# A change to a kernel

A Trainium2 kernel in raw Bass. Each change is traced through the code before it is run; then its result is given, and at the end why.

## The inputs

From the reference program:

~~~python
kernel_name = 'mk_macaron_d4_jaxref_r8_8a83c4'
~~~

The reference program's inputs, by name, type and shape:

~~~text
L0_attn_x: float32 [8, 512, 128]
L0_attn_Wqkv: float32 [384, 128]
L0_attn_bqkv: float32 [384]
L0_attn_Wr: float32 [257, 8]
L0_attn_br: float32 [257]
L0_ffn_gate_w: float32 [8, 128]
L0_ffn_experts_gate_up: float32 [8, 352, 128]
L0_ffn_experts_down: float32 [8, 128, 176]
L0_ffn_shared_gate_w: float32 [352, 128]
L0_ffn_shared_up_w: float32 [352, 128]
L0_ffn_shared_down_w: float32 [128, 352]
L0_ffn_shared_expert_gate_w: float32 [1, 128]
L1_attn_Wq: float32 [128, 128]
L1_attn_Wk: float32 [128, 128]
L1_attn_Wv: float32 [128, 1024]
L1_attn_Wo: float32 [1024, 128]
L1_ffn_in_proj_w: float32 [384, 128]
L1_ffn_in_proj_b: float32 [384]
L1_ffn_out_w: float32 [128, 128]
L1_ffn_out_b: float32 [128]
L1_ffn_ln1_g: float32 [128]
L1_ffn_ln1_b: float32 [128]
L1_ffn_router_w: float32 [8, 128]
L1_ffn_router_b: float32 [8]
L1_ffn_w1: float32 [8, 128, 128]
L1_ffn_b1: float32 [8, 128]
L1_ffn_w2: float32 [8, 128, 128]
L1_ffn_b2: float32 [8, 128]
L1_ffn_ln2_g: float32 [128]
L1_ffn_ln2_b: float32 [128]
L2_attn_Wq: float32 [128, 128]
L2_attn_Wv: float32 [128, 128]
L2_attn_Wc: float32 [128, 128]
L2_attn_Wp1: float32 [128, 128]
L2_attn_Wp2: float32 [128, 128]
L2_attn_identity: float32 [128]
L2_ffn_router_w: float32 [8, 128]
L2_ffn_expert_fc: float32 [8, 128, 512]
L2_ffn_expert_proj: float32 [8, 128, 512]
L3_attn_Wq: float32 [16, 8, 128]
L3_attn_bq: float32 [16, 8]
L3_attn_Wk: float32 [16, 8, 128]
L3_attn_bk: float32 [16, 8]
L3_attn_Wv: float32 [16, 8, 128]
L3_attn_bv: float32 [16, 8]
L3_attn_Wo: float32 [128, 128]
L3_attn_bo: float32 [128]
L3_ffn_router_w: float32 [64, 128]
L3_ffn_w_gate: float32 [64, 128, 96]
L3_ffn_w_up: float32 [64, 128, 96]
L3_ffn_w_down: float32 [64, 96, 128]
L3_ffn_ws_gate_up: float32 [128, 192]
L3_ffn_ws_down: float32 [96, 128]
~~~

## The kernel

This version passes the check below. Parts that the changes do not touch are left out, as marked.

~~~python
import numpy as np
import concourse.bass as bass
from concourse import mybir
from contextlib import ExitStack
F32 = mybir.dt.float32
BF16 = mybir.dt.bfloat16
U32 = mybir.dt.uint32
I32 = mybir.dt.int32
ALU = mybir.AluOpType
ACT = mybir.ActivationFunctionType
AX = mybir.AxisListType
NB, T, D = 8, 512, 128
N = NB * T
# ... lines 14 to 16 left out
class PoolDmaCount:
    def __init__(self, sem, base):
        self.sem, self.base = sem, base
    def wait(self, eng, n):
        eng.wait_ge(self.sem, self.base + n)
# ... lines 22 to 30 left out
    def sb(self, name, shape, dt=F32):
        return self.ctx.enter_context(self.nc.sbuf_tensor(f"{self.name}_{name}", shape, dt))
    def ps(self, name, shape=(128, 512), dt=F32):
        return self.ctx.enter_context(self.nc.psum_tensor(f"{self.name}_{name}", list(shape), dt))
    def sem(self, name):
        s = self.ctx.enter_context(self.nc.semaphore(f"{self.name}_{name}"))
        self.sems.append(s)
        return s
# ... lines 39 to 58 left out
def load_tiles(eng, dst, dram, b, permuted, sem):
    v = token_rows(dram, permuted)
    for k in range(TILES):
        src = v[bass.ds(b * TILES + k, 1)]
# ... lines 63 to 66 left out
def store_tiles(eng, dram, src, b, permuted, sem):
    v = token_rows(dram, permuted)
    for k in range(TILES):
        dst = v[bass.ds(b * TILES + k, 1)]
# ... lines 71 to 76 left out
def prep(nc, name, W, src, xnt, xn=None, permuted=False, affine=None, route=None, eps=1e-5):
    with Stage(nc, name) as st:
# ... lines 79 to 86 left out
        ident = st.sb("ident", [128, 128])
        psY = [st.ps(f"psY{i}") for i in range(2)]
# ... lines 89 to 120 left out
        y_done = st.sem("y_done")
# ... lines 122 to 128 left out
        paced = st.sem("paced")
# ... lines 130 to 139 left out
        with nc.Block() as block:
            @block.sync
            def _(sp):
                sp.dma_start(ident[:], W["ident"]).then_inc(const_in, 16)
# ... lines 144 to 150 left out
                with sp.Fori(0, NB // 2) as i:
# ... lines 152 to 156 left out
            def _(pool):
                pool.memset(half[:], -0.5).then_inc(half_set, 1)
                pool.wait_ge(half_set, 1)
                with pool.Fori(0, NB // 2) as i:
                    for s in range(2):
# ... lines 162 to 164 left out
                        if xn is not None:
                            pool.wait_ge(y_done, b + 1)
# ... lines 167 to 170 left out
                if xn is not None:
                    for s in range(2):
                        y_stored[s].wait(pool, NB // 2 * 64)
            @block.vector
            def _(v):
                v.sem_inc(x_free, 2)
                v.wait_ge(const_in, 16 * NCONST)
                with v.Fori(0, NB // 2) as i:
                    STEPS = [0]
                    PER = 2 * (3 + (2 if affine else 0)) + (2 * route["steps"] if route else 0)
                    def link(ins):
# ... lines 182 to 184 left out
                        v.sem_inc(paced, 1)
                    for s in range(2):
# ... lines 187 to 194 left out
                        v.tensor_scalar(vare[:, s], mv[:, s, :, 1], eps, None, ALU.add).then_inc(var_done, 1)
                        v.wait_ge(rstd_done, b + 1)
                        if not affine:
                            v.wait_ge(yT_ready, b + 1)
                            if xn is not None:
                                y_stored[s].wait(v, i * 64)
# ... lines 201 to 205 left out
                        if affine:
# ... lines 207 to 210 left out
                            if xn is not None:
                                y_stored[s].wait(v, i * 64)
                            link(v.tensor_tensor(z[:, s], y[:, s], o, ALU.add))
                        v.sem_inc(y_done, 1)
# ... lines 215 to 218 left out
                        link(v.tensor_tensor(lg[:], L, rb[:].unsqueeze(1).to_broadcast([128, TILES, R]), ALU.add))
# ... lines 220 to 224 left out
                        link(v.tensor_reduce(sm[:], ex[:], AX.X, ALU.add))
# ... lines 226 to 234 left out
                        if kind == "top2":
                            v.tensor_tensor(m0[:], iota[:], bc(fi[:, :, 0], E), ALU.is_equal)
                            link(v.tensor_tensor(m1[:], iota[:], bc(fi[:, :, 1], E), ALU.is_equal))
                            link(v.tensor_tensor(m0[:], m0[:], m1[:], ALU.add))
                            v.tensor_tensor(gt[:, :, 0:E], m0[:], pr[:], ALU.mult)
                            link(v.tensor_scalar(sg[:], sg[:], 1.0, None, ALU.add))
# ... lines 241 to 259 left out
            def _(pe):
# ... lines 261 to 264 left out
                with pe.Fori(0, NB // 2) as i:
                    for s in range(2):
                        b = i * 2 + s
                        out = z if affine else y
                        pe.wait_ge(y_done, b + 1)
                        pe.wait_ge(yT_copied, b + 1)
                        for k in range(TILES):
                            ins = pe.transpose(psY[s][:, k * 128:(k + 1) * 128], out[:, s, k], ident[:])
                        ins.then_inc(yT_ready, 1)
                        if route:
# ... lines 275 to 282 left out
                            for k in range(TILES):
                                ins = pe.transpose(psG[s][0:G * R, k * 128:(k + 1) * 128], parts[:, s, k], ident[:])
                            ins.then_inc(gates_turned, 1)
            @block.scalar
            def _(a):
# ... lines 288 to 294 left out
                with a.Fori(0, NB // 2) as i:
                    for s in range(2):
# ... lines 297 to 301 left out
                        a.copy(yT[:, s], psY[s][:]).then_inc(yT_copied, 1)
                        a.wait_ge(yT_copied, b + 3)
                        a.dma_start(xnt[:, bass.ds(b * T, T)], yT[:, s]).then_inc(yT_stored[s], 16)
                        if route:
# ... lines 306 to 314 left out
                            a.dma_start(route["table"][0:G * R, bass.ds(b * T, T)], gT[:, s]).then_inc(gates_stored[s], 16)
# ... lines 316 to 324 left out
def moe(nc, name, W, kind, X, xnt, table, hn=None, permuted=False):
# ... lines 326 to 330 left out
    with Stage(nc, name) as st:
# ... lines 332 to 368 left out
        up_done = st.sem("up_done")
        act_done = st.sem("act_done")
        mid_done = st.sem("mid_done")
        down_done = st.sem("down_done")
# ... lines 373 to 377 left out
        paced = st.sem("paced")
# ... lines 379 to 383 left out
        with nc.Block() as block:
            @block.sync
            def _(sp):
# ... lines 387 to 396 left out
                with sp.Fori(0, NB // 2) as i:
                    for s in range(2):
                        b = i * 2 + s
                        sp.wait_ge(in_free, b + 1)
                        sp.dma_start(xT[:, s], xnt[:, bass.ds(b * T, T)]).then_inc(x_in[s], 16)
                        sp.dma_start(g32[:, s], table[0:GR, bass.ds(b * T, T)]).then_inc(x_in[s], 16)
# ... lines 403 to 407 left out
            def _(pool):
# ... lines 409 to 412 left out
                with pool.Fori(0, NB // 2) as i:
# ... lines 414 to 420 left out
                for s in range(2):
                    stored[s].wait(pool, 64 * (NB // 2))
            @block.tensor
            def _(pe):
                pe.sem_inc(in_free, 2)
                pe.sem_inc(down_done, 2)
                pe.wait_ge(const_in, 16 * NCON[kind])
                pe.wait_ge(sel_cast, 1)
                with pe.Fori(0, NB // 2) as i:
                    for s in range(2):
# ... lines 431 to 436 left out
                        def up(c):
                            m = rows[c]
                            if kind == "L2":
# ... lines 440 to 445 left out
                                pe.matmul(psG[c % 2][:], w1[:, c * 128:(c + 1) * 128], xm[:, c // 4 % 2],
                                          start=True, stop=True).then_inc(up_done, 1)
# ... lines 448 to 452 left out
                            rep(c, m).then_inc(up_done, 1)
                        def down(c):
# ... lines 455 to 462 left out
                            ins.then_inc(down_done, 1)
# ... lines 464 to 474 left out
            def _(a):
                with a.Fori(0, NB // 2) as i:
                    for s in range(2):
                        b = i * 2 + s
                        for c in range(C):
                            m = rows[c]
                            a.wait_ge(up_done, b * C + c + 1)
# ... lines 482 to 492 left out
            def _(v):
# ... lines 494 to 498 left out
                with v.Fori(0, NB // 2) as i:
                    STEPS = [0]
                    PER = 2 * {"L0": C, "L1": 6, "L2": 0}[kind]
                    def link(ins):
# ... lines 503 to 505 left out
                        v.sem_inc(paced, 1)
                    for s in range(2):
# ... lines 508 to 511 left out
                        for c in range(C):
                            m = rows[c]
                            if kind == "L2" and c % 4 == 0:
                                e = c // 4
                                v.wait_ge(rep_done, b * 8 + e + 1)
                                if e >= 2:
                                    v.wait_ge(up_done, b * C + 4 * (e - 1))
# ... lines 519 to 522 left out
                            v.wait_ge(down_done, b * C + c + 1)
# ... lines 524 to 532 left out
                        stored[s].wait(v, i * 64)
                        O = psO[s][:].rearrange("p (k d) -> p k d", k=TILES)
                        if kind != "L1":
                            v.scalar_tensor_tensor(out=xo[:, s], in0=O, scalar=0.5, in1=xt[:, s],
                                                   op0=ALU.mult, op1=ALU.add).then_inc(out_done, 1)
                        else:
                            link(v.tensor_tensor(y2[:], O, hx[:, s], ALU.add))
# ... lines 540 to 545 left out
                            v.tensor_scalar(vare[:], mv[:, :, 1], 1e-5, None, ALU.add).then_inc(var_done, 1)
# ... lines 547 to 552 left out
                            link(v.tensor_tensor(y2[:], y2[:], gb[:, 1:2, :].to_broadcast([128, TILES, D]), ALU.add))
                            v.scalar_tensor_tensor(out=xo[:, s], in0=y2[:], scalar=0.5, in1=xt[:, s],
                                                   op0=ALU.mult, op1=ALU.add).then_inc(out_done, 1)
# ... lines 556 to 559 left out
def attention(nc, name, W, kind, xnt, S, X, out):
    key = {"rel": "A0", "block": "A1", "causal": "A2", "plain": "A3"}[kind]
    DV = 64 if kind == "causal" else HD
    VW = HEADS * DV
# ... lines 564 to 566 left out
    added = kind != "plain"
# ... lines 568 to 572 left out
    with Stage(nc, name) as st:
        ident = st.sb("ident", [128, 128])
# ... lines 575 to 578 left out
        wv = st.sb("wv", [128, VW])
# ... lines 580 to 598 left out
        psT = [st.ps(f"psT{i}") for i in range(2)]
        psO = [st.ps("psO", [128, 512 * OB])] if wide else [st.ps(f"psO{i}") for i in range(2)]
        if added:
# ... lines 602 to 629 left out
        turned = st.sem("turned")
# ... lines 631 to 643 left out
        paced = st.sem("paced")
# ... lines 645 to 652 left out
        with nc.Block() as block:
            @block.sync
            def _(sp):
                def const(dst, src):
                    sp.dma_start(dst, src).then_inc(const_in, 16)
                const(ident[:], W["ident"])
# ... lines 659 to 662 left out
                const(wv[:], W[f"{key}_wv"])
# ... lines 664 to 675 left out
                with sp.Fori(0, NB // 2) as i:
                    for s in range(2):
                        b = i * 2 + s
                        sp.wait_ge(in_free, b + 1)
                        sp.dma_start(xT[:, s], xnt[:, bass.ds(b * T, T)]).then_inc(x_in[s], 16)
                        sp.wait_ge(res_free, b + 1)
                        load_tiles(sp, xt[:, s], X, b, False, res_in[s])
                        if kind == "rel":
                            for u in range(U):
# ... lines 685 to 690 left out
                                row = S["PR"][bass.ds(b * U + u, 1)]
# ... lines 692 to 694 left out
            def _(pool):
# ... lines 696 to 700 left out
                with pool.Fori(0, NB // 2) as i:
# ... lines 702 to 705 left out
                for s in range(2):
                    stored[s].wait(pool, 64 * (NB // 2))
            @block.tensor
            def _(pe):
                pe.sem_inc(in_free, 2)
                pe.wait_ge(const_in, 16 * NCN)
                with pe.Fori(0, NB // 2) as i:
                    for s in range(2):
                        b = i * 2 + s
                        pe.wait_ge(x_in[s], i * 16 + 16)
                        for j in range(QK + NV):
# ... lines 717 to 730 left out
                            else:
# ... lines 732 to 734 left out
                                ins = pe.matmul(psP[j % 2][:, 0:w], xT[:, s, k * 128:(k + 1) * 128],
                                                wv[:, c * 512:c * 512 + w], start=True, stop=True)
# ... lines 737 to 741 left out
                        def scores(u):
                            it, h = divmod(u, PERT)
                            if u >= 2:
                                if added:
# ... lines 746 to 766 left out
                        def turn(u):
# ... lines 768 to 771 left out
                            for j in range(width(it) // 128):
                                ins = pe.transpose(psT[u % 2][:, j * 128:(j + 1) * 128],
                                                   p[:, u % 3, j * 128:(j + 1) * 128], ident[:])
                            ins.then_inc(turned, 1)
# ... lines 776 to 800 left out
                        def turn_values(it):
# ... lines 802 to 804 left out
                            for m in range(4):
                                ins = pe.transpose(psP[1][:, m * 128:(m + 1) * 128], oU[:, it % 2, m * 128:(m + 1) * 128],
                                                   ident[:])
                            ins.then_inc(tile_turned, 1)
                        def turn_output(it):
                            n = b * TILES + it
                            pe.wait_ge(tile_scaled, n + 1 + 1)
                            for c in range(OT):
# ... lines 813 to 816 left out
                                ins = pe.transpose(psP[c // 4][:, c % 4 * 128:(c % 4 + 1) * 128],
                                                   o[:, it % 2, c * 128:(c + 1) * 128], ident[:])
# ... lines 819 to 840 left out
            def _(a):
                a.wait_ge(const_in, 16 * NCN)
                a.wait_ge(queries_zero, 1)
                with a.Fori(0, NB // 2) as i:
                    for s in range(2):
# ... lines 846 to 860 left out
                        for u in range(U):
                            it, h = divmod(u, PERT)
                            a.wait_ge(max_done, b * U + u + 1)
                            if u >= 3:
                                a.wait_ge(turned, b * U + u - 2)
                            src = t[:, u % 3] if added else psS[u % 2][:]
# ... lines 867 to 877 left out
            def _(v):
# ... lines 879 to 887 left out
                with v.Fori(0, NB // 2) as i:
# ... lines 889 to 894 left out
                    for s in range(2):
                        b = i * 2 + s
                        for j in (1, 3, 4, 5, 6, 7):
                            v.wait_ge(proj_done, b * (QK + NV) + j + 1)
                            m = j % 4
                            if j < 4:
                                for g in range(4):
                                    r = slice(32 * g, 32 * g + 32)
                                    ins = v.tensor_scalar(q[r, m, g], psP[1][r], bq[r, m:m + 1], None, ALU.add)
                                ins.then_inc(qk_copied, 1)
                            else:
                                v.tensor_scalar(k_[:, m], psP[j % 2][:], bk[:, m:m + 1], -(HD ** -0.5), ALU.add,
# ... lines 907 to 912 left out
                        if kind != "causal":
                            for n in range(NV):
                                j = QK + n
                                v.wait_ge(proj_done, b * (QK + NV) + j + 1)
                                v.tensor_tensor(va[:, n, :, 0:HD], psP[j % 2][:, 0:VW].rearrange("p (h d) -> p h d", h=HEADS),
                                                bv[:].rearrange("p (h d) -> p h d", h=HEADS), ALU.add).then_inc(v_copied, 1)
                        def lowest(u):
# ... lines 920 to 922 left out
                            if added and u >= 3:
# ... lines 924 to 928 left out
                            elif block_kind:
                                link(v.tensor_tensor(t[:, u % 3], psS[u % 2][:], mask[:], ALU.add))
# ... lines 931 to 933 left out
                            else:
# ... lines 935 to 939 left out
                                v.sem_inc(paced, 1)
                                v.tensor_tensor_reduce(out=t[:, u % 3, 0:L], in0=psS[u % 2][:, 0:L], in1=plus, scale=1.0,
                                                       scalar=3e38, op0=ALU.add, op1=ALU.min,
# ... lines 943 to 945 left out
                        def copy_turned(u):
                            it, h = divmod(u, PERT)
                            v.wait_ge(turned, b * U + u + 1)
                            v.tensor_copy(pT[:, u % 2, 0:width(it)], psT[u % 2][:, 0:width(it)]).then_inc(turned_copied, 1)
# ... lines 950 to 953 left out
                        def scale_tile(it):
# ... lines 955 to 964 left out
                            if kind == "rel":
                                v.wait_ge(res_in[s], i * 64 + 64)
                                stored[s].wait(v, i * 64)
                                v.wait_ge(tile_scaled, n + 1 + 1)
                                v.tensor_tensor(xo[:, s, it], o[:, it % 2], xt[:, s, it], ALU.add).then_inc(out_done, 1)
# ... lines 970 to 976 left out
                        def finish_tile(it):
# ... lines 978 to 980 left out
                            stored[s].wait(v, i * 64)
                            if kind == "causal":
                                v.tensor_tensor(xo[:, s, it], psP[0][:, 0:D], xt[:, s, it], ALU.add).then_inc(out_done, 1)
                            else:
                                link(v.tensor_tensor(xo[:, s, it], psP[0][:, 0:D], bo[:], ALU.add))
                                v.tensor_tensor(xo[:, s, it], xo[:, s, it], xt[:, s, it], ALU.add).then_inc(out_done, 1)
# ... lines 987 to 1005 left out
def polar(nc, name, W, PT):
    with Stage(nc, name) as st:
        ident = st.sb("ident", [128, 128])
# ... lines 1009 to 1036 left out
        with nc.Block() as block:
            @block.sync
            def _(sp):
                sp.dma_start(ident[:], W["ident"]).then_inc(const_in, 16)
# ... lines 1041 to 1055 left out
            def _(pe):
# ... lines 1057 to 1070 left out
                for first, count in ((0, GROW), (GROW, SETTLE)):
                    with pe.Fori(first, first + count) as i:
# ... lines 1073 to 1080 left out
            def _(v):
                v.wait_ge(const_in, 80)
                for m in range(2):
                    v.tensor_tensor(sq[:], w0[:, m, 0], w0[:, m, 0], ALU.mult).then_inc(dve, 1)
                    v.wait_ge(dve, 2 * m + 1)
                    v.tensor_reduce(rows[:, m:m + 1], sq[:], AX.X, ALU.add).then_inc(dve, 1)
# ... lines 1087 to 1091 left out
                v.tensor_scalar(aI[:, 0], ident[:], QUINTIC[0], None, ALU.mult).then_inc(dve, 1)
                v.tensor_scalar(aI[:, 1], ident[:], CUBIC[0], None, ALU.mult).then_inc(dve, 1)
                v.wait_ge(dve, 6)
                for ph, (first, count, (_, cb, cc)) in enumerate(((0, GROW, QUINTIC), (GROW, SETTLE, CUBIC))):
                    with v.Fori(first, first + count) as i:
# ... lines 1097 to 1100 left out
                        for m in range(2):
                            v.wait_ge(gram_copied, n + 1 + m)
                            v.scalar_tensor_tensor(out=c_[:, m], in0=a[:, m], scalar=cb, in1=aI[:, ph], op0=ALU.mult,
                                                   op1=ALU.add).then_inc(dve, 1)
                        for m in range(2):
                            v.wait_ge(square_ready, n + 1 + m)
                            v.wait_ge(dve, n + 6 + 1 + m)
                            v.scalar_tensor_tensor(out=b_[:, m], in0=psA[m][:, 1], scalar=cc, in1=c_[:, m], op0=ALU.mult,
                                                   op1=ALU.add).then_inc(poly_ready, 1)
# ... lines 1110 to 1112 left out
def scan_attention(nc, name, W, xnt, X, PT):
    LEVELS = 9
    size = [513] + [256 >> k for k in range(LEVELS)]
    with Stage(nc, name) as st:
        wq = st.sb("wq", [128, 128])
        wv = st.sb("wv", [128, 128])
# ... lines 1119 to 1137 left out
        psY = [st.ps(f"psY{i}") for i in range(2)]
        combines = []
        def add(left, right, out, m, need):
            nb = min(NB, max(1, T // m))
            for b0 in range(0, NB, nb):
                combines.append((left[:, b0:b0 + nb], right[:, b0:b0 + nb], out[:, b0:b0 + nb], nb, m, need))
        for k in range(LEVELS):
# ... lines 1145 to 1147 left out
            add(lev[k][:, :, 0:2 * m:2], lev[k][:, :, 1:2 * m:2], out, m, need)
        DOWN = len(combines)
        for k in range(LEVELS - 1, -1, -1):
# ... lines 1151 to 1156 left out
            add(res[:, :, l0:l0 + 2 * w * (m - 1) + 1:2 * w], lev[k][:, :, 2:2 * m + 1:2],
# ... lines 1158 to 1181 left out
        with nc.Block() as block:
            @block.sync
            def _(sp):
                sp.dma_start(wq[:], W["S_wq"]).then_inc(const_in, 16)
                sp.dma_start(wv[:], W["S_wv"]).then_inc(const_in, 16)
# ... lines 1187 to 1191 left out
                with sp.Fori(0, NB // 2) as i:
                    for s in range(2):
                        b = i * 2 + s
                        sp.wait_ge(in_free, b + 1)
                        sp.dma_start(xT[:, s], xnt[:, bass.ds(b * T, T)]).then_inc(x_in[s], 16)
                with sp.Fori(0, NB // 2) as i:
# ... lines 1198 to 1202 left out
            def _(pool):
                pool.memset(eps[:], 1e-8).then_inc(eps_set, 1)
                with pool.Fori(0, NB // 2) as i:
# ... lines 1206 to 1209 left out
                for s in range(2):
                    stored[s].wait(pool, 64 * (NB // 2))
            @block.tensor
            def _(pe):
# ... lines 1214 to 1217 left out
                with pe.Fori(0, NB // 2) as i:
                    for s in range(2):
# ... lines 1220 to 1224 left out
                        pe.matmul(psP[1][:], wv[:], xT[:, s], start=True, stop=True).then_inc(v_ready, 1)
# ... lines 1226 to 1251 left out
                with pe.Fori(0, NB // 2) as i:
                    for s in range(2):
# ... lines 1254 to 1256 left out
                        for k in range(TILES):
                            ins = pe.matmul(psY[s][:, k * D:(k + 1) * D], g[:, s, k * 128:(k + 1) * 128], wc[:],
# ... lines 1259 to 1261 left out
            def _(a):
                a.wait_ge(eps_set, 1)
                with a.Fori(0, NB) as b:
                    a.wait_ge(q_ready, b + 1)
                    a.copy(seq[:, bass.ds(b, 1), 1:513], psP[0][:].unsqueeze(1)).then_inc(q_copied, 1)
# ... lines 1267 to 1277 left out
            def _(v):
# ... lines 1279 to 1281 left out
                with v.Fori(0, NB) as b:
                    v.wait_ge(v_ready, b + 1)
                    v.tensor_copy(val[:, bass.ds(b, 1), :], psP[1][:].unsqueeze(1)).then_inc(v_copied, 1)
# ... lines 1285 to 1299 left out
                with v.Fori(0, NB // 2) as i:
                    for s in range(2):
                        b = i * 2 + s
                        v.tensor_tensor(g[:, s].unsqueeze(1), res[:, bass.ds(b, 1), 1:513], val[:, bass.ds(b, 1), :],
# ... lines 1304 to 1306 left out
                        stored[s].wait(v, i * 64)
                        v.tensor_tensor(xo[:, s], psY[s][:].rearrange("p (k d) -> p k d", k=TILES), xt[:, s],
                                        ALU.add).then_inc(out_done, 1)
                        v.wait_ge(out_done, b + 1)
                        v.sem_inc(out_free, 1)
EX, FX, CAP = 64, 96, 64
ROWX = D + EX
def route64(nc, name, W, xnt, XW, X, SLOT):
    with Stage(nc, name) as st:
        ident = st.sb("ident", [128, 128])
        wr = st.sb("wr", [128, EX])
        wsg = st.sb("wsg", [128, 2 * FX])
        wsd = st.sb("wsd", [FX, D])
        ramp = st.sb("ramp", [EX, N])
        slot_no = st.sb("slot_no", [EX, CAP])
# ... lines 1322 to 1324 left out
        lg = st.sb("lg", [128, TILES, EX])
        mx = st.sb("mx", [128, TILES])
        ex = st.sb("ex", [128, TILES, EX])
        sm = st.sb("sm", [128, TILES])
        ri = st.sb("ri", [128, TILES])
        pr = st.sb("pr", [128, TILES, EX])
        left = st.sb("left", [128, TILES, EX])
        v8 = st.sb("v8", [128, TILES, 8])
        mk = st.sb("mk", [128, 2, TILES, EX])
        wt = st.sb("wt", [128, 2, TILES, EX])
        sg = st.sb("sg", [FX, T])
        h = st.sb("h", [FX, T])
        order = [st.sb(f"order{j}", [EX, N]) for j in range(2)]
        top = st.sb("top", [EX, CAP])
        none = st.sb("none", [EX, CAP])
        tok = st.sb("tok", [EX, CAP])
        toki = st.sb("toki", [EX, CAP], I32)
# ... lines 1342 to 1364 left out
        paced = st.sem("paced")
        slots_done = st.sem("slots_done")
        slots_stored = st.sem("slots_stored")
        with nc.Block() as block:
            @block.sync
            def _(sp):
                for dst, src in ((ident, "ident"), (wr, "L3_router"), (wsg, "L3_wsg"), (wsd, "L3_wsd"), (ramp, "L3_ramp")):
                    sp.dma_start(dst[:], W[src]).then_inc(const_in, 16)
                sp.dma_start(slot_no[:], W["iota8"][0:EX, 0:CAP]).then_inc(const_in, 16)
                sp.dma_start(X[N:N + CAP], W["zero_rows"][:, 0:D]).then_inc(const_in, 16)
                sp.dma_start(XW[N:N + CAP], W["zero_rows"]).then_inc(const_in, 16)
                with sp.Fori(0, NB // 2) as i:
                    for s in range(2):
                        b = i * 2 + s
                        sp.wait_ge(in_free, b + 1)
                        sp.dma_start(xT[:, s], xnt[:, bass.ds(b * T, T)]).then_inc(x_in[s], 16)
# ... lines 1381 to 1386 left out
            def _(pool):
                wide = XW[0:N, D:ROWX].rearrange("(g p) c -> g p c", p=128)
                with pool.Fori(0, NB // 2) as i:
                    for s in range(2):
                        b = i * 2 + s
                        pool.wait_ge(chosen, b + 1)
                        for k in range(TILES):
                            pool.dma_start(wide[bass.ds(b * TILES + k, 1)].rearrange("o p c -> (o p) c"),
# ... lines 1395 to 1397 left out
                for s in range(2):
                    stored[s].wait(pool, 64 * (NB // 2))
                    w_stored[s].wait(pool, 64 * (NB // 2))
            @block.tensor
            def _(pe):
                pe.wait_ge(const_in, 128)
                with pe.Fori(0, NB // 2) as i:
                    for s in range(2):
# ... lines 1406 to 1408 left out
                        for k in range(TILES):
                            ins = pe.matmul(psL[:, k * EX:(k + 1) * EX], xT[:, s, k * 128:(k + 1) * 128], wr[:], start=True,
                                            stop=True)
                        ins.then_inc(logits_ready, 1)
                        pe.matmul(psG[0:FX], wsg[:, 0:FX], xT[:, s], start=True, stop=True)
                        pe.matmul(psU[0:FX], wsg[:, FX:2 * FX], xT[:, s], start=True, stop=True).then_inc(shared_ready, 1)
# ... lines 1415 to 1420 left out
                        pe.sem_inc(paced, 1)
                        for k in range(TILES):
                            ins = pe.transpose(psM[0:EX, k * 128:(k + 1) * 128], mk[:, s, k], ident[:])
                        ins.then_inc(choice_turned, 1)
            @block.scalar
            def _(a):
                with a.Fori(0, NB // 2) as i:
                    for s in range(2):
                        b = i * 2 + s
                        a.wait_ge(shifted, b + 1)
                        a.activation(ex[:], lg[:], ACT.Exp).then_inc(exps_done, 1)
                        a.wait_ge(shared_ready, b + 1)
                        a.activation(sg[:], psG[0:FX], ACT.Silu).then_inc(silu_done, 1)
            @block.vector
            def _(v):
                v.sem_inc(in_free, 2)
                v.sem_inc(out_done, 1)
                v.sem_inc(choice_turned, 1)
                v.wait_ge(const_in, 128)
                with v.Fori(0, NB // 2) as i:
                    STEPS = [0]
                    PER = 2 * 9
                    def link(ins):
                        STEPS[0] += 1
                        ins.then_inc(dve, 1)
                        v.wait_ge(dve, i * PER + STEPS[0])
                        v.sem_inc(paced, 1)
                    for s in range(2):
                        b = i * 2 + s
                        v.wait_ge(logits_ready, b + 1)
                        L = psL[:, 0:TILES * EX].rearrange("p (k e) -> p k e", k=TILES)
                        link(v.tensor_reduce(mx[:], L, AX.X, ALU.max))
                        v.tensor_tensor(lg[:], L, bc(mx[:], EX), ALU.subtract).then_inc(shifted, 1)
                        v.wait_ge(exps_done, b + 1)
                        link(v.tensor_reduce(sm[:], ex[:], AX.X, ALU.add))
                        link(v.reciprocal(ri[:], sm[:]))
                        link(v.tensor_tensor(pr[:], ex[:], bc(ri[:], EX), ALU.mult))
                        for k in range(TILES):
                            ins = v.max(v8[:, k], pr[:, k])
                        link(ins)
                        for k in range(TILES):
                            ins = v.match_replace(left[:, k], v8[:, k], pr[:, k], -1.0)
                        v.tensor_reduce(sm[:], v8[:], AX.X, ALU.add)
                        link(ins)
                        v.wait_ge(choice_turned, b + 1)
                        w_stored[s].wait(v, i * 64)
                        link(v.tensor_scalar(mk[:, s], left[:], 0.0, None, ALU.is_lt))
                        link(v.reciprocal(ri[:], sm[:]))
                        link(v.tensor_tensor(left[:], pr[:], mk[:, s], ALU.mult))
                        v.tensor_tensor(wt[:, s], left[:], bc(ri[:], EX), ALU.mult).then_inc(chosen, 1)
                        v.wait_ge(silu_done, b + 1)
                        v.tensor_tensor(h[:], sg[:], psU[0:FX], ALU.mult).then_inc(h_done, 1)
                        v.wait_ge(choice_turned, b + 1 + 1)
                        v.tensor_tensor(order[0][:, bass.ds(b * T, T)], psM[0:EX], ramp[:, bass.ds(b * T, T)],
                                        ALU.mult).then_inc(choice_kept, 1)
                        v.wait_ge(shared_out, b + 1)
                        v.wait_ge(res_in[s], i * 64 + 64)
                        stored[s].wait(v, i * 64)
                        v.scalar_tensor_tensor(out=xo[:, s], in0=psO[:].rearrange("p (k d) -> p k d", k=TILES), scalar=0.5,
                                               in1=xt[:, s], op0=ALU.mult, op1=ALU.add).then_inc(out_done, 1)
                        v.wait_ge(out_done, b + 1 + 1)
                        v.wait_ge(choice_kept, b + 1)
                        v.sem_inc(in_free, 1)
                assert STEPS[0] == PER, (STEPS[0], PER)
                done = PER * (NB // 2)
                for c in range(CAP // 8):
                    part = top[:, 8 * c:8 * c + 8]
                    v.max(part, order[c % 2][:]).then_inc(dve, 1)
                    v.wait_ge(dve, done + 2 * c + 1)
                    v.match_replace(order[1 - c % 2][:], part, order[c % 2][:], 0.0).then_inc(dve, 1)
                    v.wait_ge(dve, done + 2 * c + 2)
                done += 2 * (CAP // 8)
                v.tensor_scalar(none[:], top[:], 0.0, None, ALU.is_equal).then_inc(dve, 1)
                v.wait_ge(dve, done + 1)
                v.tensor_tensor(none[:], none[:], slot_no[:], ALU.mult).then_inc(dve, 1)
                v.wait_ge(dve, done + 2)
                v.tensor_tensor(tok[:], none[:], top[:], ALU.subtract).then_inc(dve, 1)
                v.wait_ge(dve, done + 3)
                v.tensor_scalar(toki[:], tok[:], float(N), None, ALU.add).then_inc(slots_done, 1)
def experts64(nc, name, W, XW, X, SLOT):
# ... lines 1501 to 1510 stand in the diff
        y = st.sb("y", [CAP, 4, D])
        psT = [st.ps(f"psT{s}") for s in range(2)]
        psH = [st.ps(f"psH{s}") for s in range(2)]
# ... lines 1514 to 1520 stand in the diff
        up_done = st.sem("up_done")
        silu_done = st.sem("silu_done")
        h_done = st.sem("h_done")
        down_done = st.sem("down_done")
# ... lines 1525 to 1530 stand in the diff
            def _(sp):
                sp.dma_start(ident[:], W["ident"]).then_inc(const_in, 16)
# ... lines 1533 to 1567 stand in the diff
                pe.wait_ge(const_in, 16)
                with pe.Fori(0, EX // 4) as i:
                    for s in range(4):
                        e = i * 4 + s
# ... lines 1572 to 1584 stand in the diff
                    for s in range(4):
                        e = i * 4 + s
                        a.wait_ge(up_done, e + 1)
# ... lines 1588 to 1608 stand in the diff
def skewed(row, base, n):
    full = row.rearrange("o n -> (o n)")
    sub = full[base:base + 128 * (RW - 1)].rearrange("(p w) -> p w", w=RW - 1)
    return sub[:, 0:n]
def relative(nc, name, W, xnt, PR):
    U = TILES * HEADS
    with Stage(nc, name) as st:
        wq = st.sb("wq", [128, 4, 128])
        bq = st.sb("bq", [128, 4])
        wrel = st.sb("wrel", [128, 4, RW + 1])
        xT = st.sb("xT", [128, 2, T])
        q = st.sb("q", [128, 4, T])
        rp = st.sb("rp", [128, 4, RW])
        psP = [st.ps(f"psP{i}") for i in range(2)]
        psR = [st.ps(f"psR{i}") for i in range(4)]
        const_in = st.sem("const_in")
        x_in = [st.sem(f"x_in{s}") for s in range(2)]
        in_free = st.sem("in_free")
        proj_done = st.sem("proj_done")
        q_copied = st.sem("q_copied")
        rel_ready = st.sem("rel_ready")
        rel_copied = st.sem("rel_copied")
        rel_stored = [st.sem(f"rel_stored{j}") for j in range(4)]
        with nc.Block() as block:
            @block.sync
            def _(sp):
                sp.dma_start(wq[:].rearrange("p a b -> p (a b)"), W["A0_wq"]).then_inc(const_in, 16)
                sp.dma_start(bq[:], W["A0_bq"]).then_inc(const_in, 16)
                sp.dma_start(wrel[:], W["A0_wrel"].rearrange("p (g w) -> p g w", g=4)).then_inc(const_in, 16)
                with sp.Fori(0, NB // 2) as i:
                    for s in range(2):
                        b = i * 2 + s
                        sp.wait_ge(in_free, b + 1)
                        sp.dma_start(xT[:, s], xnt[:, bass.ds(b * T, T)]).then_inc(x_in[s], 16)
                        for u in range(U):
                            sp.wait_ge(rel_copied, b * U + u + 1 + 1)
                            dst = PR[bass.ds(b * U + u, 1), 0:128 * RW].rearrange("o (p w) -> (o p) w", w=RW)
                            sp.dma_start(dst, rp[:, u % 4]).then_inc(rel_stored[u % 4], 16)
                for j in range(4):
                    sp.wait_ge(rel_stored[j], NB * U // 4 * 16 + 16)
            @block.tensor
            def _(pe):
                pe.sem_inc(in_free, 2)
                pe.wait_ge(const_in, 48)
                with pe.Fori(0, NB // 2) as i:
                    for s in range(2):
                        b = i * 2 + s
                        pe.wait_ge(x_in[s], i * 16 + 16)
                        for m in range(4):
                            if m >= 2:
                                pe.wait_ge(q_copied, b * 4 + m - 1)
                            ins = pe.matmul(psP[m % 2][:], wq[:, m], xT[:, s], start=True, stop=True)
                            ins.then_inc(proj_done, 1)
                        pe.wait_ge(q_copied, b * 4 + 4)
                        pe.sem_inc(in_free, 1)
                        for u in range(U):
                            it, h = divmod(u, HEADS)
                            m, g = divmod(h, 4)
                            if u >= 4:
                                pe.wait_ge(rel_copied, b * U + u - 3 + 1)
                            else:
                                pe.wait_ge(rel_copied, b * U + 1)
                            pe.matmul(psR[u % 4][:], q[:, m, it * 128:(it + 1) * 128], wrel[:, g],
                                      start=True, stop=True).then_inc(rel_ready, 1)
            @block.vector
            def _(v):
                v.wait_ge(const_in, 48)
                with v.Fori(0, NB // 2) as i:
                    for s in range(2):
                        b = i * 2 + s
                        for m in range(4):
                            v.wait_ge(proj_done, b * 4 + m + 1)
                            v.tensor_scalar(q[:, m], psP[m % 2][:], bq[:, m:m + 1], None, ALU.add).then_inc(q_copied, 1)
            @block.scalar
            def _(a):
                a.sem_inc(rel_copied, 1)
                for j in range(4):
                    a.sem_inc(rel_stored[j], 16)
                with a.Fori(0, NB // 2) as i:
                    for s in range(2):
# ... lines 1689 to 1725 left out
def stage_L3_ffn(nc, W, X, S):
    prep(nc, "p7", W, X, S["XNT"], xn=S["XW"][0:N, 0:D])
    route64(nc, "r3", W, S["XNT"], S["XW"], S["Xfull"], S["SLOT"])
    experts64(nc, "e3", W, S["XW"], S["Xfull"], S["SLOT"])
# ... lines 1730 to 1749 left out
def program(nc, W, out, stages):
    full = nc.dram_tensor("X", [N + CAP, D], F32).ap()
    X = full[0:N]
    S = {
        "Xfull": full,
        "XW": nc.dram_tensor("XW", [N + CAP, ROWX], F32).ap(),
        "SLOT": nc.dram_tensor("SLOT", [EX, CAP], I32).ap(),
        "PT": nc.dram_tensor("PT", [2, 128, 128], F32).ap(),
        "XNT": nc.dram_tensor("XNT", [D, N], F32).ap(),
        "XN": nc.dram_tensor("XN", [N, D], F32).ap(),
        "H": nc.dram_tensor("H", [N, D], F32).ap(),
        "Y": nc.dram_tensor("Y", [N, D], F32).ap(),
        "PR": nc.dram_tensor("PR", [NB * TILES * HEADS, 128 * RW + 128], F32).ap(),
        "GT": nc.dram_tensor("GT", [27, N], F32).ap(),
# ... lines 1764 to 1772 left out
def layout(inputs):
    f = np.float32
    I = {k: np.asarray(v) for k, v in inputs.items()}
    w = {"x": I["L0_attn_x"].reshape(N, D)}
    w["ident"] = np.eye(128, dtype=f)
# ... lines 1778 to 1811 left out
    w["L3_ramp"] = np.broadcast_to(N - np.arange(N, dtype=f), (EX, N))
    w["L3_wgu"] = np.stack([I["L3_ffn_w_gate"], I["L3_ffn_w_up"]], 2).transpose(1, 0, 2, 3)
    w["L3_wd"] = I["L3_ffn_w_down"]
    w["zero_rows"] = np.zeros((CAP, ROWX), f)
# ... lines 1816 to 1865 left out
    arrays, W = {}, {}
    for name, a in layout(inputs).items():
        arrays[f"in_{name}_dram"] = a
        W[name] = nc.dram_tensor(f"in_{name}_dram", a.shape, mybir.dt.from_np(a.dtype), kind="ExternalInput").ap()
# ... lines 1870 to 1873 left out
~~~

## The check

Each version is built for the chip and then run in the instruction-level simulator with its race detector on. The run must end, and the outputs must be finite and agree with the reference within bounds. A version can fail by a data race, a semaphore race, a deadlock, NaN or inf, wrong values, a read of memory that it has not written, or a refusal by the build. The simulator fills memory that was never written with NaN and refuses most reads of bytes that still belong to an earlier tile. The race detector takes semaphore waits and drains, with what follows from them, as order. Queue order serves between TensorE's matmuls and transposes, except in the row-tile case below; on another engine it does not order a compute instruction's write after an earlier compute instruction's read, whatever the distance. It also counts as data races, when nothing orders them, two engines on one PSUM bank and 32-partition quadrant, reads included; two matmuls from different row tiles of one tiling mode into one bank and quadrant; and two Pool instructions in which different Q7 cores both read or both write the same 16 partitions, the cores being counted from each operand's start partition. A wait on an engine's compute instruction covers its earlier compute instructions. Most reads of SBUF or PSUM bytes last written under another tensor's name are refused, padding included.

## Change 1, to the kernel above

~~~diff
--- before.py
+++ after.py
@@ -1501,10 +1501,10 @@
     with Stage(nc, name) as st:
         ident = st.sb("ident", [128, 128])
         idx = st.sb("idx", [CAP, 4, 1], I32)
-        xg = st.sb("xg", [CAP, 2, ROWX])
+        xg = st.sb("xg", [CAP, 4, ROWX])
         xgT = st.sb("xgT", [128, 2, CAP])
-        wgu = st.sb("wgu", [128, 2, 2, FX])
-        wd = st.sb("wd", [FX, 2, D])
+        wgu = st.sb("wgu", [128, 4, 2, FX])
+        wd = st.sb("wd", [FX, 4, D])
         wv = st.sb("wv", [CAP, 2])
         sg = st.sb("sg", [FX, 2, CAP])
         h = st.sb("h", [FX, 2, CAP])
@@ -1514,7 +1514,7 @@
         psY = [st.ps(f"psY{s}") for s in range(2)]
         const_in = st.sem("const_in")
         idx_in = [st.sem(f"idx_in{s}") for s in range(4)]
-        w_in = [st.sem(f"w_in{s}") for s in range(2)]
+        w_in = [st.sem(f"w_in{s}") for s in range(4)]
         gathered = [st.pool_dma_sem(16 * EX // 2) for s in range(2)]
         turned = st.sem("turned")
         turned_copied = st.sem("turned_copied")
@@ -1525,6 +1525,7 @@
         picked = st.sem("picked")
         y_done = st.sem("y_done")
         added = st.pool_dma_sem(16 * EX)
+        earlier_added = st.sem("earlier_added")
         paced = st.sem("paced")
         with nc.Block() as block:
             @block.sync
@@ -1533,35 +1534,38 @@
                 with sp.Fori(0, EX // 4) as i:
                     for s in range(4):
                         e = i * 4 + s
-                        added.wait(sp, i * 64 + 16 * s)
+                        sp.wait_ge(earlier_added, e + 1)
                         sp.dma_start(idx[:, s], SLOT[bass.ds(e, 1)].rearrange("o c -> c o")).then_inc(idx_in[s], 16)
-                        if s >= 2:
-                            sp.wait_ge(down_done, e - 1 + 1)
-                        else:
-                            sp.wait_ge(down_done, i * 4 + 1)
-                        sp.dma_start(wgu[:, s % 2], W["L3_wgu"][:, bass.ds(e, 1)].rearrange("p o a f -> p (o a) f")).then_inc(w_in[s % 2], 16)
-                        sp.dma_start(wd[:, s % 2], W["L3_wd"][bass.ds(e, 1)].rearrange("o f d -> (o f) d")).then_inc(w_in[s % 2], 16)
+                        sp.wait_ge(down_done, e + 1)
+                        sp.dma_start(wgu[:, s], W["L3_wgu"][:, bass.ds(e, 1)].rearrange("p o a f -> p (o a) f")).then_inc(w_in[s], 16)
+                        sp.dma_start(wd[:, s], W["L3_wd"][bass.ds(e, 1)].rearrange("o f d -> (o f) d")).then_inc(w_in[s], 16)
             @block.gpsimd
             def _(pool):
-                with pool.Fori(0, EX // 4) as i:
+                def gather(k, n):
+                    pool.wait_ge(idx_in[k], n * 16 + 16)
+                    pool.wait_ge(turned, n * 4 + k + 1)
+                    pool.wait_ge(picked, n * 4 + k + 1)
+                    pool.sem_inc(paced, 1)
+                    pool.indirect_dma_start(out=xg[:, k], out_offset=None, in_=XW,
+                                            in_offset=bass.IndirectOffsetOnAxis(ap=idx[:, k], axis=0)
+                                            ).then_inc(gathered[k % 2].sem, 16)
+                def add(k, e):
+                    pool.wait_ge(y_done, e + 1)
+                    added.wait(pool, e * 16)
+                    pool.sem_inc(earlier_added, 1)
+                    pool.indirect_dma_start(out=X, out_offset=bass.IndirectOffsetOnAxis(ap=idx[:, k], axis=0),
+                                            in_=y[:, k], in_offset=None, compute_op=ALU.add).then_inc(added.sem, 16)
+                pool.sem_inc(earlier_added, 3)
+                gather(0, 0)
+                gather(1, 0)
+                with pool.Fori(0, EX // 4 - 1) as i:
                     for s in range(4):
-                        e = i * 4 + s
-                        pool.wait_ge(idx_in[s], i * 16 + 16)
-                        if s >= 2:
-                            pool.wait_ge(turned, e - 1 + 1)
-                            pool.wait_ge(picked, e - 1 + 1)
-                        else:
-                            pool.wait_ge(turned, i * 4 + 1)
-                            pool.wait_ge(picked, i * 4 + 1)
-                        pool.sem_inc(paced, 1)
-                        pool.indirect_dma_start(out=xg[:, s % 2], out_offset=None, in_=XW,
-                                                in_offset=bass.IndirectOffsetOnAxis(ap=idx[:, s], axis=0)
-                                                ).then_inc(gathered[s % 2].sem, 16)
-                        pool.wait_ge(y_done, e + 1)
-                        added.wait(pool, e * 16)
-                        pool.sem_inc(paced, 1)
-                        pool.indirect_dma_start(out=X, out_offset=bass.IndirectOffsetOnAxis(ap=idx[:, s], axis=0),
-                                                in_=y[:, s], in_offset=None, compute_op=ALU.add).then_inc(added.sem, 16)
+                        gather((s + 2) % 4, i + (s + 2) // 4)
+                        add(s, i * 4 + s)
+                for s in range(4):
+                    if s < 2:
+                        gather(s + 2, EX // 4 - 1)
+                    add(s, EX - 4 + s)
                 added.wait(pool, EX * 16)
             @block.tensor
             def _(pe):
@@ -1572,13 +1576,13 @@
                         q = s % 2
                         gathered[q].wait(pe, (i * 2 + s // 2) * 16 + 16)
                         pe.sem_inc(paced, 1)
-                        pe.transpose(psT[q][:, 0:CAP], xg[:, q, 0:D], ident[0:CAP, 0:CAP]).then_inc(turned, 1)
+                        pe.transpose(psT[q][:, 0:CAP], xg[:, s, 0:D], ident[0:CAP, 0:CAP]).then_inc(turned, 1)
                         pe.wait_ge(turned_copied, e + 1)
-                        pe.wait_ge(w_in[q], (i * 2 + s // 2) * 32 + 32)
-                        pe.matmul(psH[q][0:FX, 0:CAP], wgu[:, q, 0], xgT[:, q], start=True, stop=True)
-                        pe.matmul(psH[q][0:FX, CAP:2 * CAP], wgu[:, q, 1], xgT[:, q], start=True, stop=True).then_inc(up_done, 1)
+                        pe.wait_ge(w_in[s], i * 32 + 32)
+                        pe.matmul(psH[q][0:FX, 0:CAP], wgu[:, s, 0], xgT[:, q], start=True, stop=True)
+                        pe.matmul(psH[q][0:FX, CAP:2 * CAP], wgu[:, s, 1], xgT[:, q], start=True, stop=True).then_inc(up_done, 1)
                         pe.wait_ge(h_done, e + 1)
-                        pe.matmul(psY[q][0:CAP, 0:D], h[:, q], wd[:, q], start=True, stop=True).then_inc(down_done, 1)
+                        pe.matmul(psY[q][0:CAP, 0:D], h[:, q], wd[:, s], start=True, stop=True).then_inc(down_done, 1)
             @block.scalar
             def _(a):
                 with a.Fori(0, EX // 4) as i:
@@ -1588,21 +1592,21 @@
                         a.activation(sg[:, s % 2], psH[s % 2][0:FX, 0:CAP], ACT.Silu).then_inc(silu_done, 1)
             @block.vector
             def _(v):
-                v.sem_inc(down_done, 1)
-                v.sem_inc(turned, 1)
-                v.sem_inc(picked, 1)
+                v.sem_inc(down_done, 4)
+                v.sem_inc(turned, 4)
+                v.sem_inc(picked, 4)
                 with v.Fori(0, EX // 4) as i:
                     for s in range(4):
                         e = i * 4 + s
                         q = s % 2
-                        v.wait_ge(turned, e + 1 + 1)
+                        v.wait_ge(turned, e + 1 + 4)
                         v.tensor_copy(xgT[:, q], psT[q][:, 0:CAP]).then_inc(turned_copied, 1)
-                        v.tensor_copy(wv[:, q:q + 1], xg[:, q, bass.ds(e + D, 1)]).then_inc(picked, 1)
+                        v.tensor_copy(wv[:, q:q + 1], xg[:, s, bass.ds(e + D, 1)]).then_inc(picked, 1)
                         v.wait_ge(silu_done, e + 1)
                         v.tensor_tensor(h[:, q], sg[:, q], psH[q][0:FX, CAP:2 * CAP], ALU.mult).then_inc(h_done, 1)
-                        v.wait_ge(down_done, e + 1 + 1)
-                        v.wait_ge(picked, e + 1 + 1)
-                        added.wait(v, i * 64)
+                        v.wait_ge(down_done, e + 1 + 4)
+                        v.wait_ge(picked, e + 1 + 4)
+                        v.wait_ge(earlier_added, e + 1)
                         v.tensor_scalar(y[:, s], psY[q][0:CAP, 0:D], wv[:, q:q + 1], 0.5, ALU.mult,
                                         ALU.mult).then_inc(y_done, 1)
 RW = 511
~~~

### Trace

1. The hunks in order.
 - Buffers: `xg` goes from 2 to 4 slots, `wgu` from 2 to 4, `wd` from 2 to 4.
 - Semaphores: `w_in` goes from 2 to 4. `gathered` stays at 2. `earlier_added` is new.
 - Sync: the `idx` load waits on `earlier_added` and the weight loads on `down_done` at `e + 1`, into slot `s`.
 - Pool: the loop becomes `gather` and `add`, with gathers running two experts ahead, two peeled at the front and two at the back.
 - TensorE: reads slot `s` of `xg`, `wgu` and `wd`, and waits on `w_in[s]`. The `gathered[q]` wait is unchanged.
 - Vector: the initial credits of `down_done`, `turned` and `picked` rise from 1 to 4. The waits go from `e + 1 + 1` to `e + 1 + 4`, and the `y` write waits on `earlier_added`.

2. Space. `ROWX` is 128 + 64 = 192 floats, so `xg` grows by 1536 bytes per partition, `wgu` by 1536 and `wd` by 1024. That is about 4 KiB. The growth is small.

3. Trip counts of the Pool program. The front issues gathers 0 and 1. In trip i, s = 0..3 issues gathers 4i+2, 4i+3, 4i+4, 4i+5 and adds 4i..4i+3. The last trip, i = 14, ends at gather 61 and add 59. The tail issues gathers 62 and 63 (k = 2, 3, n = 15) and adds 60..63. Each of the 64 appears once. Each `gathered` semaphore receives 32 × 16 = 512, which is the declared `16 * EX // 2`.

4. Does `earlier_added` protect `idx` and `y`? It starts at 3. At add e, Pool waits until `added` has e × 16, meaning adds 0..e-1 have landed, and then raises it to e + 4. Sync's wait for e' + 1 is therefore met at add e'-3, when adds through e'-4 have landed. Slot e' % 4 of `idx` was last read by gather and add e'-4. The add followed `y_done`, which needed that gather's rows, so both readers are finished. The Vector wait `v.wait_ge(earlier_added, e + 1)` protects `y[:, s]` by the same arithmetic. The first four experts pass on the 3 credits plus add 0's increment, which comes before expert 3 needs it. The `added` semaphore never has two adds in flight, because `added.wait(pool, e * 16)` precedes each one.

5. Can it deadlock? Gather e+2 stands before add e. It needs `idx` e+2, so `earlier_added` ≥ e+3, which add e-1 supplied. It needs `turned` ≥ e+3, which with 4 credits means transpose e-2. Sync reaches `idx` e+2 after the weights of e+1, which need the down matmul of expert e-3. All of these are earlier experts. At the end, gather 63 needs `earlier_added` ≥ 64, and add 60 has raised it to 64. No cycle exists.

6. Weights. `sp.wait_ge(down_done, e + 1)` with 4 credits means the down matmul of e-4 is complete, and it was the last reader of slot s. `w_in[s]` then takes 32 per trip, and TensorE waits for `i * 32 + 32`, the whole sum. The next pair on that semaphore cannot be issued before that matmul, so each wait has only one pair it can count. This closes.

7. Slots of `xg`. Gather e waits for `turned` and `picked` at e + 1, which means both readers of slot e % 4 for expert e-4 are finished. Slot reuse is closed by those two waits.

8. Vector write after read on `wv[:, q]`. The copy at e overwrites what `tensor_scalar` at e-2 read. Between them Vector waits on `picked` for the copy of e-1 (`v.wait_ge(picked, e + 1 + 4)` in that trip). That copy stands after the `tensor_scalar` of e-2, and a wait on an engine's compute instruction covers its earlier compute instructions. `psY[q]` is closed through `h_done`, raised by a Vector instruction later than the same `tensor_scalar`. `psT[q]` is closed by TensorE's own earlier `turned_copied` wait.

9. Credits of 4. Could TensorE's first `turned` increment stand in for Vector's `sem_inc(turned, 4)`? Gather 0 waits `picked` ≥ 1, which only Vector raises, after its `turned` increment. Transpose 0 needs gather 0. So the credits come first.

10. Is one gather in flight per `gathered` semaphore? The increment is `then_inc(gathered[k % 2].sem, 16)`, so experts 0 and 2 share `gathered[0]`. Formerly gather 2 waited for `turned` ≥ 2 with one credit, which means transpose 0, and transpose 0 had waited for gather 0 to land. Now `gather(2, 0)` waits for:
 - `idx_in[2]` ≥ 16, whose load needs `earlier_added` ≥ 3, given by the initial 3, and the weight-load waits ahead of it on Sync, which need `down_done` ≥ 1 and 2, given by credits;
 - `turned` ≥ 3, already 4;
 - `picked` ≥ 3, already 4.
 The order on Pool is gather 0, gather 1, gather 2, then add 0 with its `y_done` wait. Nothing makes gather 2 wait for gather 0's completion.

11. What TensorE's wait then means. For e = 0 it is `gathered[0].wait(pe, 16)`. Both gathers 0 and 2 can be posting to that semaphore, up to 32 increments in all. The Trainium skill's DMA page states that a DMA's 16 is made of separate +1 writes from 16 engines that finish independently. It also states that two in-flight DMAs sharing one semaphore can satisfy a threshold before the first has landed, and it asks for one semaphore per in-flight slot. So a mix such as 15 from gather 0 and 1 from gather 2 reaches 16.

12. Does the shared Pool queue repair this? The same page says that DMAs through one engine or queue are not ordered in their completion, and that nothing orders DMAs across the 16 engines. Issue order therefore gives no order between gather 0's last increment and gather 2's first.

13. Middle trip, i = 5, s = 2: `gather(0, 6)` is expert 24 and waits for `turned` ≥ 25, which is transpose 20. The previous user of `gathered[0]` is gather 22. The `y_done` wait of add 21 covers experts through 21 only. These two waits do not show gather 22 complete beside gather 24 while TensorE waits for (5 × 2 + 1) × 16 + 16 = 192. The same holds at the end: gather 62 waits for `turned` ≥ 63, transpose 58. The fault is sure only at the start: later, Pool's `added.wait(pool, e * 16)` also stands between a gather and the one two experts on.

14. Consequences. The wait on `gathered` is ambiguous, and `pe.transpose(... xg[:, s, 0:D] ...)` behind it may read rows not yet landed. The second is a data race derived from the first. The wait that different increments can meet comes before the read.

15. Weighing. Indices, counts, slot reuse and progress all close. The standing fault is the two `gathered` semaphores left serving gathers two experts apart, now allowed to overlap by the four credits. It appears at the first expert on the structure of the waits. The forecast is a semaphore race on `gathered[0]`. The remaining doubt is whether the detector grants Pool's DMA queue a completion order that the Trainium skill denies, or names the `xg` read first.

Verdict before the run: it fails with a semaphore race (chance of passing: 14 in 100).

### Result

The version failed with a semaphore race.

~~~text
SemaphoreRace: Pool (I-30928) increments semaphore 100:pool_dma0 from 4384 to 4400 and is not ordered after PE (I-31064)'s wait for it >= 4384, which can be met by Pool (I-30901) (incremented it to 4384) and also by this update: on hardware the wait may pass after either.
~~~

## Trying a fix

Step 10 found this. Above its base of 4368, `gathered[0]`, the message's `pool_dma0`, takes gather 0 to 4384 and gather 2 to 4400, beside TensorE's wait for 4384. Gather e must follow transpose e-2. With four credits, that is `turned` at e + 3.

~~~diff
--- before.py
+++ after.py
@@ -1544,5 +1544,5 @@
                 def gather(k, n):
                     pool.wait_ge(idx_in[k], n * 16 + 16)
-                    pool.wait_ge(turned, n * 4 + k + 1)
+                    pool.wait_ge(turned, n * 4 + k + 3)
                     pool.wait_ge(picked, n * 4 + k + 1)
                     pool.sem_inc(paced, 1)
~~~

Gather e now follows transpose e-2, hence TensorE's wait on the same semaphore, for both parities. Gathers 0 and 1 need 3 and 4, which the credits give; gather 63 needs 66 of the 68 reached. Gather e+2 before add e needs only transpose e, which needs no add later than e-4, so no cycle appears. Buffers and semaphores stay the same. What remains is a fault hidden behind the first message, perhaps in the new `earlier_added` order. Chance of passing: 90 in 100.

The patched version passed the check.

The run confirms that the changed wait clears the report, and no second fault showed; the patched version was not run on a chip. The patch cures the fault. It gives up the overlap of gather 2 with gather 0 and keeps the slots and lookahead. The forecast's "needs no add later than e-4" holds only for adds that have landed: gather e's index load also needs `earlier_added` at e + 1, raised just before add e-3 is issued; no cycle follows. The base of 4368 stands in no printed line; it is inferred by taking the message's first increment as gather 0's. That gather e "must follow" transpose e-2 is one way only: one `gathered` semaphore per slot would also part the counts, since gather e already waits for transpose e-4. That was not run.

## Why change 1 failed

The message names an increment that TensorE's wait can count by mistake, and the Trainium skill's DMA page gives the reason: a transfer's 16 is sixteen independent +1 writes, so overlapping transfers can fill a threshold early. On a chip the transpose could read rows of `xg` not yet landed (not run). Before the change, one credit tied gather 2 to transpose 0, and Pool also stood behind add 1's `y_done` wait.

The trace in hindsight. The deciding steps 10 and 11 hold. The result settles step 15's doubt: the checker grants Pool's transfers no completion order here and names the semaphore before the `xg` read. Step 14's derived read of unlanded rows was not reported; the patched version orders gather e after transpose e-2, so each `gathered` wait has one gather to count and that read lacks its cause.

To carry over. When a change deepens DMA prefetch by adding slots and raising initial credits, check each completion semaphore still shared between slots: where the consumer waits for one transfer at a time and not for the whole sum of those in flight, the order before a new transfer must prove either that the consumer's wait for the previous transfer on that semaphore has passed, or that the increments which that wait counts have all arrived. Otherwise give the two transfers separate semaphores.
